# A change to a kernel

A Trainium2 kernel in raw Bass. Each change is traced through the code before it is run; then its result is given, and at the end why.

## The inputs

From the reference program:

~~~python
kernel_name = 'mk_gps_d2_gnn_r32_aa2be9'
~~~

The reference program's inputs, by name, type and shape:

~~~text
x: float32 [3125, 256]
src: int32 [50000]
dst: int32 [50000]
edge_type_8: int32 [50000]
L0_gnn_weight: float32 [8, 256, 256]
L0_gnn_h_bias: float32 [256]
L0_gnn_loop_weight: float32 [256, 256]
L0_mix_t: float32 [4]
L0_mix_w_qkv: float32 [256, 384]
L0_mix_mem_kv: float32 [2, 4, 32, 4]
L0_mix_w_out: float32 [128, 256]
L0_mix_b_out: float32 [256]
L0_mix_g_out: float32 [256]
L0_mix_g_pre: float32 [256]
L0_ffn_Wg: float32 [256, 8]
L0_ffn_bg: float32 [8]
L0_ffn_bias: float32 [8]
L0_ffn_W1: float32 [8, 256, 512]
L0_ffn_b1: float32 [8, 512]
L0_ffn_W2: float32 [8, 512, 256]
L0_ffn_b2: float32 [8, 256]
L1_gnn_comps: float32 [3, 8, 4]
L1_gnn_bases: float32 [3, 4, 256, 256]
L1_gnn_roots: float32 [3, 256, 256]
L1_gnn_biases: float32 [3, 256]
L1_mix_w_qkv: float32 [256, 1536]
L1_mix_w_out: float32 [512, 256]
L1_mix_b_out: float32 [256]
L1_ffn_Wr: float32 [256, 8]
L1_ffn_br: float32 [8]
L1_ffn_ln_g: float32 [8, 256]
L1_ffn_ln_b: float32 [8, 256]
L1_ffn_W1: float32 [8, 256, 1024]
L1_ffn_b1: float32 [8, 1024]
L1_ffn_W2: float32 [8, 1024, 256]
L1_ffn_b2: float32 [8, 256]
~~~

## The kernel

This version passes the check below. Parts that the changes do not touch are left out, as marked.

~~~python
import concourse.bass as bass
from concourse import mybir
from contextlib import ExitStack
F32 = mybir.dt.float32
I32 = mybir.dt.int32
ALU = mybir.AluOpType
ACT = mybir.ActivationFunctionType
X = mybir.AxisListType.X
NODES, D = 3125, 256
P = 125
T = NODES // P
U = 5
TI = T // U
KC = D // 128
R = 8
EDGES = 50000
EC = EDGES // P
GROUP = 256
GROUPS = (EDGES + T * (GROUP - 1)) // GROUP
GS = 4
GROUPS = -(-GROUPS // GS) * GS
GU = 8
GR = GROUPS // GU
CH = GROUP // 128
COLS = GROUPS * CH
OS = 8
OL = 6
PADC = OS * CH
NE = 8
SLOT = 256
SLOTS = (2 * NODES + NE * (SLOT - 1)) // SLOT
SLOTS += SLOTS % 2
EPS = 1e-5
SCU = 8
HEAD = 8
HEAD_DMA = 16
class Chain:
    def __init__(self, eng, sem):
        self.eng, self.sem, self.n, self.base = eng, sem, 0, 0
    def __call__(self, ins):
        self.step(ins)
        self.wait()
    def step(self, ins):
        ins.then_inc(self.sem, 1)
        self.n += 1
    def wait(self):
        self.eng.wait_ge(self.sem, self.n)
    def loop(self, i, steps):
        self.base = self.n
        self.n = self.base + i * steps
    def end(self, rounds, steps):
        self.n = self.base + rounds * steps
def gps_block(nc, x_in, src, dst, etype, w0, hb0, wl0, t0, wqkv0, memkv, wout0, bout0, gout0, gpre0,
# ... lines 54 to 56 left out
    with ctx:
        def sb(name, shape, dt=F32):
            return ctx.enter_context(nc.sbuf_tensor(name, shape, dt))
        def sem(name):
            return ctx.enter_context(nc.semaphore(name))
        def dram(name, shape, dt=F32):
            return nc.dram_tensor(name, shape, dt, kind="Internal").ap()
# ... lines 64 to 74 left out
        hst = sb("hst", [P, 2, R, D])
        stage = sb("stage", [P, U, D])
        xT = sb("xT", [128, U, KC, P])
        G = sb("G", [128, GS, CH, D])
        wq0 = G[:, 0:KC, :, :].rearrange("p k c d -> p k (c d)")[:, :, 0:384]
        oh = sb("oh", [128, GS, CH, P])
        ohs = [oh[:, q] for q in range(GS)] + [xT[:, 1 + q] for q in range(OS - GS)]
        ohb = [0, GROUPS + GS, 2 * GROUPS + GS + OL]
        moe = sb("moe", [128, 5 * EC + T * 129])
        hT = moe[:, 0:2048].rearrange("p (j s) -> p j s", s=SLOT)
        xsr = [moe[:, 2048 + 512 * a:2560 + 512 * a].rearrange("p (a d) -> p a d", d=D) for a in range(2)]
        xsT = [moe[:, 3072 + 512 * a:3584 + 512 * a].rearrange("p (k s) -> p k s", s=SLOT) for a in range(2)]
        ysb = [moe[:, 4096 + 512 * a:4608 + 512 * a].rearrange("p (a d) -> p a d", d=D) for a in range(2)]
        ohT = moe[0:P, 4096:4608].rearrange("p (z c n) -> p z c n", z=2, n=128)
# ... lines 89 to 94 left out
        SA = [accb[0:P, EC * n:EC * (n + 1)] for n in range(9)]
# ... lines 96 to 101 left out
        typ = sb("typ", [128, COLS + PADC])
        dstl = sb("dstl", [128, COLS + PADC])
        inv = sb("inv", [128, COLS + PADC])
# ... lines 105 to 115 left out
        iota = sb("iota", [128, GROUPS + GU])
# ... lines 117 to 151 left out
        mcol = sm[:, 512:513]
        rden = sm[:, 513:514]
        dg = sm[:, 520:648]
        ctxs = sm[:, 648:776]
        ctxT = sm[:, 776:904]
        M0 = sm[:, 904:1160]
        tq = sb("tq", [128, 2, CH, R])
        dT = moe[:, 3584:4096].rearrange("p (j c) -> p j c", j=4)
        zer = moe[:, 5 * EC:5 * EC + 512]
        kt = hst[:, 0, 0:2, :].rearrange("p a d -> p (a d)")
        vt = hst[:, 0, 2:4, :].rearrange("p a d -> p (a d)")
        sqv = hst[:, 1, 0:4, :].rearrange("p a d -> p (a d)")
        M1 = moe[:, 0:1024].rearrange("p (j d) -> p j d", d=D)
        wqT = moe[:, 1024:2048].rearrange("p (k j c) -> p k j c", k=KC, j=4)
        pb = [ctx.enter_context(nc.psum_tensor(f"pb{i}", [128, 512], F32)) for i in range(8)]
# ... lines 167 to 182 left out
        s_xT = sem("s_xT")
        s_blk = sem("s_blk")
        s_eva = [sem(f"s_ev{j}") for j in range(6)]
        s_hst = [sem(f"s_hst{j}") for j in range(2)]
        s_pos = sem("s_pos")
        s_cst = sem("s_cst")
        s_sct = [sem(f"s_sct{j}") for j in range(2)]
        s_recl = sem("s_recl")
        s_srt = sem("s_srt")
        s_gix = sem("s_gix")
        s_G = [sem(f"s_G{j}") for j in range(GS)]
        s_ohs = sem("s_ohs")
        s_oh = sem("s_oh")
        s_oT = sem("s_oT")
        s_oC = sem("s_oC")
        s_iP = sem("s_iP")
        s_iv = sem("s_iv")
        s_sg = sem("s_sg")
        s_acc = sem("s_acc")
        s_kst = sem("s_kst")
        s_ktr = sem("s_ktr")
        s_kxT = sem("s_kxT")
        s_kmm = sem("s_kmm")
        s_kev = sem("s_kev")
        s_kss = sem("s_kss")
        s_krt = sem("s_krt")
        s_krc = sem("s_krc")
        s_kkk = sem("s_kkk")
# ... lines 211 to 227 left out
        s_mx = sem("s_mx")
        s_mh = sem("s_mh")
        s_ma = sem("s_ma")
        s_my = [sem(f"s_my{j}") for j in range(2)]
        s_mo = [sem(f"s_mo{j}") for j in range(2)]
# ... lines 233 to 235 left out
        s_cmbd = sem("s_cmbd")
# ... lines 237 to 247 left out
        def row(ap, n=128):
            return ap.partition_broadcast(n)
# ... lines 250 to 254 left out
        NEV = [0, 0, 0, 0, 0, 0]
# ... lines 256 to 258 left out
        PASSES = {}
        def tile_pass(name, nk, blocks):
            k = len(PASSES)
            inst = dict(k=k, nk=nk, blocks=blocks, ev=[NEV[j] for j in range(len(blocks))],
                        blk=sum(len(q["blocks"]) * T for q in PASSES.values()))
            for j in range(len(blocks)):
                NEV[j] += T
            PASSES[name] = inst
# ... lines 267 to 274 left out
        HSTN = {"gnn0": 0, "gnn1": 1, "gnn2": 2}
# ... lines 276 to 295 left out
            def transposes(i, s):
                t = i * U + s
                pe.wait_ge(s_stg, k0 + t + 1)
                if s >= 2:
                    pe.wait_ge(s_xT, HEAD + k0 + t - 1)
                else:
                    pe.wait_ge(s_xT, HEAD + k0 + i * U)
                for k in range(nk):
                    last = nc.tensor.transpose(pb[6 + s % 2][:, P * k:P * (k + 1)],
                                               stage[:, s, 128 * k:128 * (k + 1)], ident[0:P, 0:P])
                last.then_inc(s_trn, 1)
# ... lines 307 to 322 left out
        def pass_dve(dve, name, evac):
            q = PASSES[name]
            nb = len(q["blocks"])
            with dve.Fori(0, TI) as i:
                for s in range(U):
                    t = i * U + s
                    for j, (_, e) in enumerate(q["blocks"]):
                        if e == "v":
                            dve.wait_ge(s_blk, HEAD + q["blk"] + nb * t + j + 1)
                            evac(dve, i, s, j)
        def hx_free(eng, name, i, s):
            n = HSTN[name]
            per = (3, 2)[s % 2]
            eng.wait_ge(s_hst[s % 2], HEAD_DMA + 16 * (n * per * TI + per * i + s // 2))
        def hx_copy(eng, name, copy):
            def evac(e, i, s, j):
                hx_free(e, name, i, s)
                copy(hst[:, s % 2, 2 * j:2 * j + 2, :], pb[j][0:P, :].rearrange("p (a d) -> p a d", d=D))\
                    .then_inc(s_eva[j], 1)
            return evac
        def hx_store(sp, name):
            q = PASSES[name]
            with sp.Fori(0, TI) as i:
                for s in range(U):
                    for j in range(4):
                        sp.wait_ge(s_eva[j], HEAD + q["ev"][j] + i * U + s + 1)
                        sp.sem_inc(s_turn_sp, 1)
                    sp.dma_start(hx_v[bass.ds(i * U + s, 1), :, :, :].rearrange("a p r d -> (a p) r d"),
                                 hst[:, s % 2, :, :]).then_inc(s_hst[s % 2], 16)
        def hx_done(eng, name):
            n = HSTN[name] + 1
            for z, per in enumerate((3, 2)):
                eng.wait_ge(s_hst[z], HEAD_DMA + 16 * n * per * TI)
        H = [f0_w1.shape[2], f1_w1.shape[2]]
        MW = [(f0_w1, f0_b1, f0_w2, f0_b2, None, None), (f1_w1, f1_b1, f1_w2, f1_b2, f1_g, f1_b)]
        wreg = [tmpb, accb]
        NLOAD = [2, 4]
        def gnn_weights_sp(sp, n):
            for k in range(KC):
                sp.dma_start(tmpb[:, 1024 * k:1024 * (k + 1)].rearrange("p (b n) -> p b n", b=4),
                             bases[n].rearrange("b (k p) n -> k p b n", p=128)[k]).then_inc(s_w1l, 16)
                sp.dma_start(wcat[:, k, R * D:], roots[n].rearrange("(k p) n -> k p n", p=128)[k]).then_inc(s_w1l, 16)
        def mw1(n, z):
            return wreg[z][:, 0:2 * H[n]].rearrange("p (k h) -> p k h", k=KC)
        def mw2(n, z):
            return wreg[z][:, 2048:2048 + 2 * H[n]].rearrange("p (j d) -> p j d", d=D)
        def moe_sp(sp, n):
            w1, b1, w2, b2, g, b = MW[n]
            HC = H[n] // 128
# ... lines 372 to 374 left out
            def store(i, z):
                sp.wait_ge(s_mo[z], HEAD + n * SLOTS // 2 + i + 1)
                sp.dma_start(ys_d.rearrange("(m a p) d -> m p a d", p=128, a=2)[bass.ds(2 * i + z, 1)]
                             .rearrange("m p a d -> (m p) a d"), ysb[z]).then_inc(s_ys[z], 16)
            def load_rows(i, z):
                e = sp.value_load(eidr[0:1, n, bass.ds(2 * i + z, 1)], min_val=0, max_val=NE - 1)
                sp.dma_start(xsr[z], xs_d.rearrange("(m a p) d -> m p a d", p=128, a=2)[bass.ds(2 * i + z, 1)]
                             .rearrange("m p a d -> (m p) a d")).then_inc(s_ml[z], 16)
                sp.dma_start(par[0:HC, z, :], b1[bass.ds(e, 1)].rearrange("a (j p) -> (a j) p", p=128)).then_inc(s_ml[z], 16)
                if g is not None:
                    for m, v in enumerate((g, b)):
                        sp.dma_start(par[HC + 2 * m:HC + 2 * m + 2, z, :],
                                     v[bass.ds(e, 1)].rearrange("a (j p) -> (a j) p", p=128)).then_inc(s_ml[z], 16)
                sp.dma_start(mw1(n, z), w1[bass.ds(e, 1)].rearrange("a (k p) h -> (a p) k h", p=128)).then_inc(s_mw1[z], 16)
            def load_second(i, z):
                e = sp.value_load(eidr[0:1, n, bass.ds(2 * i + z, 1)], min_val=0, max_val=NE - 1)
                sp.dma_start(mw2(n, z), w2[bass.ds(e, 1)].rearrange("a (j p) d -> (a p) j d", p=128)).then_inc(s_mw2[z], 16)
                sp.dma_start(b2c[:, z, :], b2[bass.ds(e, 1)].rearrange("a d -> (a d)").partition_broadcast(128))\
                    .then_inc(s_mw2[z], 16)
# ... lines 394 to 400 left out
                    store(i, z)
                    load_second(i + 1, z)
            for z in range(2):
                store(SLOTS // 2 - 1, z)
        def bins(engine, first):
            return nc.values_load_multi_w_load_instructions(binr[0:1, bass.ds(first, GU)], [engine],
                                                            min_val=0, max_val=T - 1)[1]
        def groups(eng, body, first=0):
            with eng.Fori(first, GR) as i:
                for u in range(GU):
                    body(i, u)
            for u in range(GROUPS % GU):
                body(GR, u)
        def groups_beside(eng, n, body, beside):
            for u in range(GU):
                body(0, u)
                beside(0, u, True, False)
            with eng.Fori(1, T) as i:
                for u in range(GU):
                    body(i, u)
                    beside(i, u, True, n == 1)
            if n == 1:
                for u in range(GU):
                    beside(T, u, False, True)
            groups(eng, body, T)
        def gather_pool(pool, n):
            g = nc.gpsimd
            def rows(i, u):
                q, half = u % GS, u // GS
                at = n * GROUPS + i * GU + u
                if q == 0:
                    pool.wait_ge(s_sg, HEAD + at - GS)
                    g.tensor_copy(gixs[:, half, :, :], gid[:, bass.ds((i * GU + u) * CH, GS * CH)]
                                  .rearrange("p (a b) -> p a b", b=CH)).then_inc(s_gix, 1)
                    pool.wait_ge(s_gix, n * (GROUPS // GS) + i * 2 + half + 1)
                pool.wait_ge(s_sg, HEAD + at - GS + 1)
                pool.sem_inc(s_turn, 1)
                for c in range(CH):
# ... lines 439 to 457 left out
        def combine_pool(pool, n):
# ... lines 459 to 461 left out
            with pool.Fori(0, TI) as i:
                pool.wait_ge(s_cmbd, HEAD + n * T + i * U)
                for m in range(2):
                    g.tensor_copy(mix[:, m, :], pwi[:, m, bass.ds(i * U, U)]).then_inc(s_cix, 1)
                pool.wait_ge(s_cix, 2 * (n * TI + i) + 2)
                for s in range(U):
                    if s >= 2:
                        pool.wait_ge(s_cmbd, HEAD + n * T + i * U + s - 1)
                    pool.sem_inc(s_turn, 1)
                    for m in range(2):
# ... lines 472 to 474 left out
        def prefix_pe(pe, n, operand):
            pe.wait_ge(s_v2p, operand)
            nc.tensor.matmul(pb[7][0:P, 0:n], tri[0:P, 0:P], tot[:, 0:n], start=True, stop=True)
            nc.tensor.matmul(pb[6][0:P, 0:n], ones[0:P, 0:P], tot[:, 0:n], start=True, stop=True).then_inc(s_q, 1)
        def gather_pe(pe, n):
            banks = 4 if n == 0 else 2
            def invert_t(g, q):
                pe.wait_ge(s_oh, ohb[1] + g + 1)
                pe.wait_ge(s_oC, HEAD + g)
                for c in range(CH):
                    last = nc.tensor.transpose(pb[2][0:P, 128 * c:128 * (c + 1)], ohs[q][:, c, :], ident[:, :])
                last.then_inc(s_oT, 1)
            tiles = []
            def invert_m(g, z, g_u):
                b = tiles[g_u]
                pe.wait_ge(s_oC, HEAD + g + 1)
                pe.wait_ge(s_iv, HEAD + 3 * g)
                for c in range(CH):
                    last = nc.tensor.matmul(pb[3][:, R * c:R * (c + 1)], ohT[:, z, c, :],
                                            cnt[:, bass.ds(b, 1), :].rearrange("p a r -> p (a r)"), start=True, stop=True)
                last.then_inc(s_iP, 1)
            def sums(i, u):
                g = i * GU + u
                at = n * GROUPS + g
                q = u % GS
                if n == 1:
                    pe.wait_ge(s_ohs, g + 1)
                else:
                    pe.wait_ge(s_oh, ohb[n] + g + 1)
                pe.wait_ge(s_G[q], 16 * CH * (n * (GROUPS // GS) + i * 2 + u // GS + 1))
                pe.wait_ge(s_acc, HEAD + at - banks + 1)
                for c in range(CH):
                    last = nc.tensor.matmul(pb[u % banks][0:P, 0:D], ohs[u if n == 1 else q][:, c, :], G[:, q, c, :],
                                            start=(c == 0), stop=(c == CH - 1))
                if n == 0:
                    for c in range(CH):
                        last = nc.tensor.matmul(pb[4 + u % banks][0:P, 0:R], oh[:, q, c, :],
                                                toh[:, bass.ds(g * CH + c, 1), :].rearrange("p a r -> p (a r)"),
                                                start=(c == 0), stop=(c == CH - 1))
                last.then_inc(s_sg, 1)
                if n == 1:
                    invert_t(g + OL - 1, (u + OL - 1) % OS)
                    if u == 0:
                        tiles[:] = bins(mybir.EngineType.PE, g + OL - 2)
                    invert_m(g + OL - 2, u % 2, u)
            if n == 1:
                tiles[:] = bins(mybir.EngineType.PE, 0)
                invert_t(0, 0)
                for q in range(1, OL - 1):
                    invert_t(q, q)
                    invert_m(q - 1, (q - 1) % 2, q - 1)
            if n == 0:
                groups(pe, sums)
                return
            def beside(i, u, now, late):
                k = (n - 1) * T + i
                if now and u == 1:
                    pe.wait_ge(s_kst, k + 1)
                    for c in range(KC):
                        last = nc.tensor.transpose(pb[7][:, P * c:P * (c + 1)], stage[:, 0, 128 * c:128 * (c + 1)],
                                                   ident[0:P, 0:P])
                    last.then_inc(s_ktr, 1)
                if late and u in (3, 4):
                    pe.wait_ge(s_kkk, HEAD + i)
                    pe.wait_ge(s_kev, HEAD + i)
                    for h in (2 * (u - 3), 2 * (u - 3) + 1):
                        last = nc.tensor.matmul(pb[6][:, 128 * h:128 * (h + 1)], vt[:, 128 * h:128 * (h + 1)],
                                                kt[:, 128 * h:128 * (h + 1)], start=False, stop=False,
                                                skip_group_check=True)
                    if u == 4:
                        last.then_inc(s_dt, 1)
                if now and n == 1 and u in (3, 4, 5, 6):
                    if u == 3:
                        pe.wait_ge(s_kxT, k + 1)
                    pe.wait_ge((s_kkk, s_kev)[(u - 3) // 2], HEAD + i)
                    c, kv = (u - 3) % 2, (u - 3) // 2
                    last = nc.tensor.matmul(pb[4 + kv][0:P, :], xT[:, 0, c, :], wkv[:, c, 512 * kv:512 * (kv + 1)],
                                            start=(c == 0), stop=(c == KC - 1))
                    if c == KC - 1:
                        last.then_inc(s_kmm, 1)
                if now and n == 2 and u == 3:
                    pe.wait_ge(s_kxT, k + 1)
                    pe.wait_ge(s_kev, HEAD + k)
                    for c in range(KC):
                        last = nc.tensor.matmul(pb[3][0:P, 0:D], xT[:, 0, c, :], P1v[:, c, :],
                                                start=(c == 0), stop=(c == KC - 1))
                    last.then_inc(s_kmm, 1)
            groups_beside(pe, n, sums, beside)
        def moe_pe(pe, n):
            HC = H[n] // 128
            NL = 16 * NLOAD[n]
# ... lines 566 to 568 left out
            def transposes(i, z):
                pe.wait_ge(s_ml[z], b0 + NL * (i + 1))
                pe.wait_ge(s_mx, HEAD + n * SLOTS + 2 * i + z)
                for k in range(KC):
                    for a in range(2):
                        nc.tensor.transpose(pb[7][:, 256 * k + 128 * a:256 * k + 128 * (a + 1)],
                                            xsr[z][:, a, 128 * k:128 * (k + 1)], ident[:, :])
                nc.tensor.transpose(pb[6][:, 0:np_], par[0:np_, z, :], ident[0:np_, 0:np_]).then_inc(s_mt, 1)
            def tile(i, z, ahead):
                pe.wait_ge(s_mx, HEAD + n * SLOTS + 2 * i + z + 1)
                pe.wait_ge(s_mw1[z], 16 * (n * SLOTS // 2 + i + 1))
                for j in range(HC):
                    h0 = hb + HC * (2 * i + z) + j
                    pe.wait_ge(s_ma, HEAD + (h0 - 3 if j >= 4 else h0 - j))
                    for k in range(KC):
                        last = nc.tensor.matmul(pb[j % 4][:, 0:SLOT], mw1(n, z)[:, k, 128 * j:128 * (j + 1)],
# ... lines 585 to 590 left out
                for a in range(2):
                    for j in range(HC):
                        if a == 0:
                            pe.wait_ge(s_ma, HEAD + hb + HC * (2 * i + z) + j + 1)
                        last = nc.tensor.matmul(pb[4 + z][:, D * a:D * (a + 1)],
                                                hT[:, j, 128 * a:128 * (a + 1)], mw2(n, z)[:, j, :],
# ... lines 597 to 604 left out
        def moe_act(act, n):
            HC = H[n] // 128
            hb = (0, SLOTS * (H[0] // 128))[n]
            ac = nc.scalar
            act.wait_ge(s_v2a, (5, 6)[n])
            ac.activation(pw[:, 1, :], pw[:, 1, :], ACT.Exp).then_inc(s_a2v, 1)
            act.wait_ge(s_rt, n + 1)
            with act.Fori(0, TI) as i:
                for s in range(U):
                    act.wait_ge(s_dfr, HEAD + n * T + U * i)
                    ac.activation(stage[:, s, :], xn[:, bass.ds(i * U + s, 1), :].rearrange("p a d -> p (a d)"),
                                  ACT.Copy).then_inc(s_dsp, 1)
            with act.Fori(0, SLOTS // 2) as i:
                for z in range(2):
                    for j in range(HC):
# ... lines 620 to 622 left out
                        ac.activation(hT[:, j, :], pb[j % 4][:, 0:SLOT], (ACT.Relu, ACT.Gelu)[n],
                                      bias=parT[:, z, j:j + 1]).then_inc(s_ma, 1)
        def NEVQ(name, j=0):
            return PASSES[name]["ev"][j] + T
# ... lines 627 to 639 left out
        def prefix(dve, ch, n, size, shift, q):
            v = nc.vector
            dve.sem_inc(s_v2p, 1)
            dve.wait_ge(s_q, q)
            ch(v.tensor_scalar(tti[:, 0:n], pb[6][0:P, 0:n], float(size - 1), None, ALU.add))
            ch(v.tensor_scalar(tti[:, 0:n], tti[:, 0:n], shift, None, ALU.arith_shift_right))
            ch(v.tensor_copy(tt[:, 0:n], tti[:, 0:n]))
            ch(v.tensor_tensor_scan(bs[:, 0:n], ones[0:P, 0:n], tt[:, 0:n], 0.0, ALU.mult, ALU.add))
            ch(v.tensor_tensor(bs[:, 0:n], bs[:, 0:n], tt[:, 0:n], ALU.subtract))
            ch(v.scalar_tensor_tensor(off[:, 0:n], bs[:, 0:n], float(size), pb[7][0:P, 0:n], ALU.mult, ALU.add))
        def gather_dve(dve, n):
            v = nc.vector
            banks = 4 if n == 0 else 2
            def onehots(g, q):
                for c in range(CH):
                    col = g * CH + c
                    if n == 2:
                        last = v.tensor_scalar(oh[:, q, c, :], iota[:, 0:P], dstl[:, bass.ds(col, 1)],
                                               inv[:, bass.ds(col, 1)], ALU.is_equal, ALU.mult)
                    else:
                        last = v.tensor_scalar(ohs[q][:, c, :], iota[:, 0:P], dstl[:, bass.ds(col, 1)], None, ALU.is_equal)
                last.then_inc(s_oh, 1)
            def invert(g, z):
                v.tensor_tensor(tq[:, z, :, :], typ[:, bass.ds(g * CH, CH)].unsqueeze(2).to_broadcast([128, CH, R]),
                                iota[:, 0:R].unsqueeze(1).to_broadcast([128, CH, R]), ALU.is_equal).then_inc(s_iv, 1)
                dve.wait_ge(s_iP, HEAD + g + 1)
                dve.wait_ge(s_iv, HEAD + 3 * g + 1)
                v.tensor_tensor(tq[:, z, :, :], tq[:, z, :, :], pb[3][:, 0:CH * R].rearrange("p (c r) -> p c r", r=R), ALU.mult)\
                    .then_inc(s_iv, 1)
                dve.wait_ge(s_iv, HEAD + 3 * g + 2)
                v.tensor_reduce(inv[:, bass.ds(g * CH, CH)], tq[:, z, :, :], X, ALU.add).then_inc(s_iv, 1)
            tiles = []
            def add(i, u):
                g = i * GU + u
                if u == 0:
                    tiles[:] = bins(mybir.EngineType.DVE, g)
                b = tiles[u]
                dve.wait_ge(s_sg, HEAD + n * GROUPS + g + 1)
                dve.wait_ge(s_acc, HEAD + n * GROUPS + g)
                at = acc[:, bass.ds(b, 1), :].rearrange("p a d -> p (a d)")
                if n == 0:
                    ct = cnt[:, bass.ds(b, 1), :].rearrange("p a d -> p (a d)")
                    v.tensor_tensor(ct, ct, pb[4 + u % banks][0:P, 0:R], ALU.add)
                v.tensor_tensor(at, at, pb[u % banks][0:P, 0:D], ALU.add).then_inc(s_acc, 1)
                if n == 1:
                    onehots(g + OL, (u + OL) % OS)
                    invert(g + OL - 2, u % 2)
                else:
                    onehots(g + GS, u % GS)
            for q in range(OL if n == 1 else GS):
                onehots(q, q)
            if n == 1:
                for q in range(OL - 2):
                    invert(q, q % 2)
            if n == 0:
                groups(dve, add)
                return
            def beside(i, u, now, late):
                k = (n - 1) * T + i
                if now and n == 2 and u == 4:
                    dve.wait_ge(s_kmm, HEAD + 2 * T + i + 1)
                    xt = x[:, bass.ds(i, 1), :].rearrange("p a d -> p (a d)")
                    v.tensor_tensor(xt, pb[3][0:P, 0:D], xt, ALU.add).then_inc(s_kev, 1)
                if late and u == 0:
                    dve.wait_ge(s_sqk, 2 * i)
                    v.tensor_reduce(var[:, 8:16], sqv[:, 512:1024].rearrange("p (h d) -> p h d", d=64), X, ALU.add)\
                        .then_inc(s_kss, 1)
                    dve.wait_ge(s_kss, HEAD + 3 * i - 1)
                    v.tensor_scalar(var, var, 1.0 / 64, EPS, ALU.mult, ALU.add).then_inc(s_kss, 1)
                if late and u == 1:
                    dve.wait_ge(s_krt, i)
                    v.reciprocal(var, var).then_inc(s_krc, 1)
                    dve.wait_ge(s_krc, 2 * i - 1)
                    v.tensor_tensor(rkv, var[:, 0:8], var[:, 8:16], ALU.mult).then_inc(s_krc, 1)
                    dve.wait_ge(s_krc, 2 * i)
                    dve.wait_ge(s_dt, HEAD + i - 1)
                    v.tensor_tensor(kt.rearrange("p (h d) -> p h d", d=64),
                                    pb[4][0:P, :].rearrange("p (h d) -> p h d", d=64),
                                    rkv.unsqueeze(2).to_broadcast([P, 8, 64]), ALU.mult).then_inc(s_kkk, 1)
                if now and n == 1 and u == 6:
                    dve.wait_ge(s_sqk, 2 * i + 1)
                    v.tensor_reduce(var[:, 0:8], sqv[:, 0:512].rearrange("p (h d) -> p h d", d=64), X, ALU.add)\
                        .then_inc(s_kss, 1)
            groups_beside(dve, n, add, beside)
        def gather_act(act, n):
            ac = nc.scalar
            def onehot_t(g, z):
                act.wait_ge(s_oT, g + 1)
                act.wait_ge(s_iP, HEAD + g - 1)
                ac.activation(ohT[:, z, :, :], pb[2][0:P, 0:CH * 128].rearrange("p (c e) -> p c e", e=128), ACT.Copy)\
                    .then_inc(s_oC, 1)
            def scale(i, u):
                g = i * GU + u
                q = u % GS
                act.wait_ge(s_iv, HEAD + 3 * g + 3)
                for c in range(CH):
                    last = ac.activation(ohs[u][:, c, :], ohs[u][:, c, :], ACT.Copy, scale=inv[:, bass.ds(g * CH + c, 1)])
                last.then_inc(s_ohs, 1)
            def ahead(i, u):
                a = u + OL - 3
                if not isinstance(i, int) or i * GU + a < GROUPS:
                    scale(i + a // GU, a % GU)
                onehot_t(i * GU + u + OL - 1, (u + OL - 1) % 2)
            def beside(i, u, now, late):
                k = (n - 1) * T + i
                if late and u == 0:
                    act.wait_ge(s_kmm, HEAD + 2 * i)
                    act.wait_ge(s_dt, HEAD + i - 1)
                    ac.activation(vt, pb[5][0:P, :], ACT.Copy).then_inc(s_kev, 1)
                if now and u == 0:
                    act.wait_ge(s_ktr, HEAD + k)
                    ac.activation(stage[:, 0, :], xn[:, bass.ds(i, 1), :].rearrange("p a d -> p (a d)"), ACT.Copy)\
                        .then_inc(s_kst, 1)
                if late and u == 1:
                    act.wait_ge(s_kss, HEAD + 3 * i)
                    ac.activation(var, var, ACT.Sqrt).then_inc(s_krt, 1)
                if now and u == 2:
                    act.wait_ge(s_ktr, HEAD + k + 1)
                    act.wait_ge(s_kmm, HEAD + (2 * i if n == 1 else 2 * T + i))
                    ac.activation(xT[:, 0, :, :], pb[7][:, 0:KC * P].rearrange("p (k n) -> p k n", n=P), ACT.Copy)\
                        .then_inc(s_kxT, 1)
                if now and n == 1 and u in (5, 7):
                    kv = (u - 5) // 2
                    act.wait_ge(s_kmm, HEAD + 2 * i + kv + 1)
                    act.wait_ge(s_kss, HEAD + 3 * i)
                    ac.activation(sqv[:, 512 * kv:512 * (kv + 1)], pb[4 + kv][0:P, :], ACT.Square).then_inc(s_sqk, 1)
            if n == 1:
                for q in range(OL - 1):
                    onehot_t(q, q % 2)
                for q in range(OL - 3):
                    scale(0, q)
                groups_beside(act, n, ahead, beside)
            else:
                with act.Fori(0, T) as i:
                    for u in range(GU):
                        beside(i, u, True, False)
        def moe_dve(dve, ch, n):
            v = nc.vector
            name = ("gate0", "gate1")[n]
            HC = H[n] // 128
# ... lines 780 to 784 left out
            def evac(e, i, s, j):
                v.tensor_tensor(lg[:, bass.ds(i * U + s, 1), :].rearrange("p a e -> p (a e)"), pb[0][0:P, 0:NE], gb,
                                ALU.add).then_inc(s_eva[0], 1)
            pass_dve(dve, name, evac)
            dve.wait_ge(s_eva[0], HEAD + NEVQ(name))
            lj = lg[:, :, :].unsqueeze(2).to_broadcast([P, T, NE, NE])
            le = lg[:, :, :].unsqueeze(3).to_broadcast([P, T, NE, NE])
# ... lines 792 to 839 left out
            def outputs(i, z):
                dve.wait_ge(s_my[z], HEAD + n * SLOTS // 2 + i + 1)
                dve.wait_ge(s_ys[z], HEAD_DMA + 16 * (n * SLOTS // 2 + i))
                v.tensor_tensor(ysb[z], pb[4 + z][:, :].rearrange("p (a d) -> p a d", d=D),
                                b2c[:, z, :].unsqueeze(1).to_broadcast([128, 2, D]), ALU.add).then_inc(s_mo[z], 1)
# ... lines 845 to 957 left out
            def scatter(i, first):
                for z in range(2):
                    c = i * 2 * SCU + z * SCU
                    if not first:
                        pool.wait_ge(s_sct[z], 16 * SCU * i)
                    g.tensor_copy(scix[:, z, :], posi[:, bass.ds(c, SCU)]).then_inc(s_cst, 1)
                    g.tensor_copy(scrc[:, z, :, :], rec[:, bass.ds(c, SCU), :]).then_inc(s_cst, 1)
                    pool.wait_ge(s_cst, 4 * i + 2 * z + 2)
                    pool.sem_inc(s_turn, 1)
                    for m in range(SCU):
                        g.indirect_dma_start(rec_d, bass.IndirectOffsetOnAxis(scix[:, z, m:m + 1], axis=0),
                                             scrc[:, z, m, :], None).then_inc(s_sct[z], 16)
# ... lines 970 to 984 left out
        def _(pe):
# ... lines 986 to 988 left out
            def done(ins):
                ins.then_inc(s_q, 1)
# ... lines 991 to 1024 left out
            for j in range(4):
                pe.wait_ge(s_eva[j], HEAD + NEVQ("gnn2", j))
            for j in range(4):
                done(nc.tensor.matmul(pb[j // 2][:, D * (j % 2):D * (j % 2 + 1)], dT[:, j, :], wo1[:, j, :],
# ... lines 1029 to 1045 left out
            moe_pe(pe, 1)
        @block.scalar
        def _(act):
            ac = nc.scalar
            def square(src_, dst_):
                ac.activation(dst_, src_, ACT.Square).then_inc(s_sq, 1)
            for m in (s_xT, s_eva[1], s_eva[3], s_oC, s_ma, s_kev):
                act.sem_inc(m, HEAD)
            RA = [0]
            def root(o, count=None):
                act.wait_ge(s_rsv, (RA[0] if count is None else count) + 1)
                ac.activation(o, o, ACT.Sqrt).then_inc(s_rsa, 1)
                if count is None:
                    RA[0] += 1
            def ln_act(n):
                act.wait_ge(s_lnc, n + 1)
                square(tmp, xn[:, :, :])
                root(va)
            def tsrc(a):
                return lambda t: a[:, bass.ds(t, 1), :].rearrange("p a d -> p (a d)")
# ... lines 1066 to 1070 left out
            act.wait_ge(s_v2a, 1)
            ac.activation(tmp[:, :, 0:128], tmp[:, :, 0:128], ACT.Exp).then_inc(s_a2v, 1)
            act.wait_ge(s_v2a, 2)
            ac.activation(memk[:, :], memk[:, :], ACT.Exp)
            ac.activation(tmp[:, :, 128:256], tmp[:, :, 128:256], ACT.Exp).then_inc(s_a2v, 1)
            act.wait_ge(s_v2p, 7)
            act.wait_ge(s_v2a, 3)
# ... lines 1078 to 1100 left out
        def _(dve):
            ch = Chain(dve, s_vec)
            v = nc.vector
            AX = X
            def bt(a, n):
                return a.unsqueeze(2).to_broadcast([a.shape[0], a.shape[1], n])
            def btm(a, n):
                return a.unsqueeze(1).to_broadcast([a.shape[0], n, a.shape[1]])
            RS = [0]
            def rsq(o, scale, eps, lo=None, mul=1.0, count=None):
                k = RS[0] if count is None else count
                if lo is None:
                    v.tensor_scalar(o, o, scale, eps, ALU.mult, ALU.add).then_inc(s_rsv, 1)
                else:
                    v.tensor_scalar(o, o, lo, None, ALU.max).then_inc(s_rsv, 1)
                dve.wait_ge(s_rsa, k + 1)
                ch(v.reciprocal(o, o))
                if mul != 1.0:
                    ch(v.tensor_scalar(o, o, mul, None, ALU.mult))
                if count is None:
                    RS[0] += 1
            def ln(n):
                ch(v.tensor_reduce(mu, x[:, :, :], AX, ALU.add))
                ch(v.tensor_scalar(mu, mu, 1.0 / D, None, ALU.mult))
                v.tensor_tensor(tmp, x[:, :, :], bt(mu, D), ALU.subtract).then_inc(s_lnc, 1)
                dve.wait_ge(s_sq, SQ[n])
                ch(v.tensor_reduce(va, xn[:, :, :], AX, ALU.add))
                rsq(va, 1.0 / D, EPS)
                v.tensor_tensor(xn[:, :, :], tmp, bt(va, D), ALU.mult).then_inc(s_ln, 1)
                dve.wait_ge(s_ln, n + 1)
            SQ = [1, 4, 5, 6]
            for m in [s_eva[0], s_eva[2], s_eva[4], s_eva[5], s_acc, s_mx, s_cmbd, s_iv, s_kss, s_kkk] + s_mo:
                dve.sem_inc(m, HEAD)
            dve.wait_ge(s_edge, 48)
            dve.wait_ge(s_const, 2)
            dst_f, typ_f, bin_f, posf, t1, t2, gof = SA[3], SA[4], SA[5], SA[6], SA[7], SA[8], SA[1]
            ch.step(v.tensor_copy(dst_f, SA[1].bitcast(I32)))
            ch.step(v.tensor_copy(typ_f, SA[2].bitcast(I32)))
# ... lines 1139 to 1237 left out
            def mix0_evac(e, i, s, j):
                v.tensor_tensor(tmp[:, bass.ds(i * U + s, 1), :].rearrange("p a d -> p (a d)"), pb[0][0:P, 0:D],
                                bc[0:P, 1, :], ALU.add).then_inc(s_eva[0], 1)
# ... lines 1241 to 1302 left out
_INS = ['x', 'src', 'dst', 'edge_type_8', 'L0_gnn_weight', 'L0_gnn_h_bias', 'L0_gnn_loop_weight', 'L0_mix_t',
# ... lines 1304 to 1308 left out
def kernel(**inputs):
# ... lines 1310 to 1315 left out
    for name in _INS:
        a = _np.ascontiguousarray(inputs[name])
        arrays[f"in_{name}_dram"] = a
        args.append(nc.dram_tensor(f"in_{name}_dram", a.shape, _mybir.dt.from_np(a.dtype), kind="ExternalInput").ap())
    args.append(nc.dram_tensor("out_dram", (3125, 256), _mybir.dt.float32, kind="ExternalOutput").ap())
# ... lines 1321 to 1324 left out
~~~

## The check

Each version is built for the chip and then run in the instruction-level simulator with its race detector on. The run must end, and the outputs must be finite and agree with the reference within bounds. A version can fail by a data race, a semaphore race, a deadlock, NaN or inf, wrong values, a read of memory that it has not written, or a refusal by the build. The simulator fills memory that was never written with NaN and refuses most reads of bytes that still belong to an earlier tile. The race detector takes semaphore waits and drains, with what follows from them, as order. Queue order serves between TensorE's matmuls and transposes, except in the row-tile case below; on another engine it does not order a compute instruction's write after an earlier compute instruction's read, whatever the distance. It also counts as data races, when nothing orders them, two engines on one PSUM bank and 32-partition quadrant, reads included; two matmuls from different row tiles of one tiling mode into one bank and quadrant; and two Pool instructions in which different Q7 cores both read or both write the same 16 partitions, the cores being counted from each operand's start partition. A wait on an engine's compute instruction covers its earlier compute instructions. Most reads of SBUF or PSUM bytes last written under another tensor's name are refused, padding included.

## Change 1, to the kernel above

~~~diff
--- before.py
+++ after.py
@@ -25,7 +25,7 @@
 COLS = GROUPS * CH
 OS = 8
 OL = 6
-PADC = OS * CH
+PADC = 3 * OS * CH
 NE = 8
 SLOT = 256
 SLOTS = (2 * NODES + NE * (SLOT - 1)) // SLOT
@@ -78,8 +78,8 @@
         G = sb("G", [128, GS, CH, D])
         wq0 = G[:, 0:KC, :, :].rearrange("p k c d -> p k (c d)")[:, :, 0:384]
         oh = sb("oh", [128, GS, CH, P])
-        ohs = [oh[:, q] for q in range(GS)] + [xT[:, 1 + q] for q in range(OS - GS)]
-        ohb = [0, GROUPS + GS, 2 * GROUPS + GS + OL]
+        ohs = [oh[:, q, :, :] for q in range(GS)] + [xT[:, 1 + q, :, :] for q in range(OS - GS)]
+        ohb = [0, GROUPS + GS, GROUPS + GS + OL]
         moe = sb("moe", [128, 5 * EC + T * 129])
         hT = moe[:, 0:2048].rearrange("p (j s) -> p j s", s=SLOT)
         xsr = [moe[:, 2048 + 512 * a:2560 + 512 * a].rearrange("p (a d) -> p a d", d=D) for a in range(2)]
@@ -155,7 +155,10 @@
         ctxs = sm[:, 648:776]
         ctxT = sm[:, 776:904]
         M0 = sm[:, 904:1160]
-        tq = sb("tq", [128, 2, CH, R])
+        tq = sb("tq", [128, CH, R])
+        dsts = sb("dsts", [128, GU * CH])
+        typs = sb("typs", [128, GU * CH])
+        invs = sb("invs", [128, GU * CH])
         dT = moe[:, 3584:4096].rearrange("p (j c) -> p j c", j=4)
         zer = moe[:, 5 * EC:5 * EC + 512]
         kt = hst[:, 0, 0:2, :].rearrange("p a d -> p (a d)")
@@ -191,12 +194,12 @@
         s_srt = sem("s_srt")
         s_gix = sem("s_gix")
         s_G = [sem(f"s_G{j}") for j in range(GS)]
-        s_ohs = sem("s_ohs")
         s_oh = sem("s_oh")
         s_oT = sem("s_oT")
         s_oC = sem("s_oC")
         s_iP = sem("s_iP")
         s_iv = sem("s_iv")
+        s_col = sem("s_col")
         s_sg = sem("s_sg")
         s_acc = sem("s_acc")
         s_kst = sem("s_kst")
@@ -404,7 +407,9 @@
                 store(SLOTS // 2 - 1, z)
         def bins(engine, first):
             return nc.values_load_multi_w_load_instructions(binr[0:1, bass.ds(first, GU)], [engine],
-                                                            min_val=0, max_val=T - 1)[1]
+                                                            min_val=0, max_val=T - 1,
+                                                            skip_runtime_bounds_check_because="a count of the T - 1 "
+                                                            "tiles after the first")[1]
         def groups(eng, body, first=0):
             with eng.Fori(first, GR) as i:
                 for u in range(GU):
@@ -479,16 +484,14 @@
         def gather_pe(pe, n):
             banks = 4 if n == 0 else 2
             def invert_t(g, q):
-                pe.wait_ge(s_oh, ohb[1] + g + 1)
-                pe.wait_ge(s_oC, HEAD + g)
                 for c in range(CH):
                     last = nc.tensor.transpose(pb[2][0:P, 128 * c:128 * (c + 1)], ohs[q][:, c, :], ident[:, :])
                 last.then_inc(s_oT, 1)
             tiles = []
-            def invert_m(g, z, g_u):
-                b = tiles[g_u]
-                pe.wait_ge(s_oC, HEAD + g + 1)
-                pe.wait_ge(s_iv, HEAD + 3 * g)
+            def invert_m(g, z, b, first=False):
+                pe.wait_ge(s_oC, g + 1)
+                if not first:
+                    pe.wait_ge(s_iv, g)
                 for c in range(CH):
                     last = nc.tensor.matmul(pb[3][:, R * c:R * (c + 1)], ohT[:, z, c, :],
                                             cnt[:, bass.ds(b, 1), :].rearrange("p a r -> p (a r)"), start=True, stop=True)
@@ -498,7 +501,9 @@
                 at = n * GROUPS + g
                 q = u % GS
                 if n == 1:
-                    pe.wait_ge(s_ohs, g + 1)
+                    if u == 0:
+                        tiles[:] = bins(mybir.EngineType.PE, g + 3)
+                    invert_m(g + 3, (u + 3) % 2, tiles[u])
                 else:
                     pe.wait_ge(s_oh, ohb[n] + g + 1)
                 pe.wait_ge(s_G[q], 16 * CH * (n * (GROUPS // GS) + i * 2 + u // GS + 1))
@@ -513,16 +518,14 @@
                                                 start=(c == 0), stop=(c == CH - 1))
                 last.then_inc(s_sg, 1)
                 if n == 1:
-                    invert_t(g + OL - 1, (u + OL - 1) % OS)
-                    if u == 0:
-                        tiles[:] = bins(mybir.EngineType.PE, g + OL - 2)
-                    invert_m(g + OL - 2, u % 2, u)
+                    invert_t(g + 4, (u + 4) % OS)
             if n == 1:
                 tiles[:] = bins(mybir.EngineType.PE, 0)
+                pe.wait_ge(s_oh, ohb[1] + OL)
                 invert_t(0, 0)
-                for q in range(1, OL - 1):
-                    invert_t(q, q)
-                    invert_m(q - 1, (q - 1) % 2, q - 1)
+                for q in range(3):
+                    invert_m(q, q % 2, tiles[q], q == 0)
+                    invert_t(q + 1, q + 1)
             if n == 0:
                 groups(pe, sums)
                 return
@@ -650,47 +653,66 @@
         def gather_dve(dve, n):
             v = nc.vector
             banks = 4 if n == 0 else 2
-            def onehots(g, q):
+            def onehots(g, q, sem_=None):
                 for c in range(CH):
+                    if n == 1:
+                        last = v.tensor_scalar(ohs[q][:, c, :], iota[:, 0:P], dsts[:, q * CH + c:q * CH + c + 1], None,
+                                               ALU.is_equal)
+                        continue
                     col = g * CH + c
                     if n == 2:
                         last = v.tensor_scalar(oh[:, q, c, :], iota[:, 0:P], dstl[:, bass.ds(col, 1)],
                                                inv[:, bass.ds(col, 1)], ALU.is_equal, ALU.mult)
                     else:
-                        last = v.tensor_scalar(ohs[q][:, c, :], iota[:, 0:P], dstl[:, bass.ds(col, 1)], None, ALU.is_equal)
-                last.then_inc(s_oh, 1)
-            def invert(g, z):
-                v.tensor_tensor(tq[:, z, :, :], typ[:, bass.ds(g * CH, CH)].unsqueeze(2).to_broadcast([128, CH, R]),
-                                iota[:, 0:R].unsqueeze(1).to_broadcast([128, CH, R]), ALU.is_equal).then_inc(s_iv, 1)
+                        last = v.tensor_scalar(oh[:, q, c, :], iota[:, 0:P], dstl[:, bass.ds(col, 1)], None, ALU.is_equal)
+                last.then_inc(sem_ or s_oh, 1)
+            def stage_round(to, array, i, count):
+                v.tensor_copy(to[:, :], array[:, bass.ds(i * GU * CH, GU * CH)]).then_inc(s_col, 1)
+                dve.wait_ge(s_col, count)
+            def invert(g, q):
                 dve.wait_ge(s_iP, HEAD + g + 1)
-                dve.wait_ge(s_iv, HEAD + 3 * g + 1)
-                v.tensor_tensor(tq[:, z, :, :], tq[:, z, :, :], pb[3][:, 0:CH * R].rearrange("p (c r) -> p c r", r=R), ALU.mult)\
-                    .then_inc(s_iv, 1)
-                dve.wait_ge(s_iv, HEAD + 3 * g + 2)
-                v.tensor_reduce(inv[:, bass.ds(g * CH, CH)], tq[:, z, :, :], X, ALU.add).then_inc(s_iv, 1)
+                for c in range(CH):
+                    k = q * CH + c
+                    last = v.scalar_tensor_tensor(tq[:, c, :], iota[:, 0:R], typs[:, k:k + 1], pb[3][:, R * c:R * (c + 1)],
+                                                  ALU.is_equal, ALU.mult, accum_out=invs[:, k:k + 1])
+                last.then_inc(s_iv, 1)
+            def keep(i):
+                v.tensor_copy(inv[:, bass.ds(i * GU * CH, GU * CH)], invs[:, :])
             tiles = []
             def add(i, u):
                 g = i * GU + u
+                if n == 1:
+                    if u == 5:
+                        stage_round(typs, typ, i + 1, 2 + 2 * i + 2)
+                    invert(g + 3, (u + 3) % GU)
+                    if u == 4:
+                        dve.wait_ge(s_iv, g + 4)
+                        keep(i)
                 if u == 0:
                     tiles[:] = bins(mybir.EngineType.DVE, g)
                 b = tiles[u]
+                dve.wait_ge(s_acc, HEAD + n * GROUPS + g)
                 dve.wait_ge(s_sg, HEAD + n * GROUPS + g + 1)
-                dve.wait_ge(s_acc, HEAD + n * GROUPS + g)
                 at = acc[:, bass.ds(b, 1), :].rearrange("p a d -> p (a d)")
                 if n == 0:
                     ct = cnt[:, bass.ds(b, 1), :].rearrange("p a d -> p (a d)")
                     v.tensor_tensor(ct, ct, pb[4 + u % banks][0:P, 0:R], ALU.add)
-                v.tensor_tensor(at, at, pb[u % banks][0:P, 0:D], ALU.add).then_inc(s_acc, 1)
+                last = v.tensor_tensor(at, at, pb[u % banks][0:P, 0:D], ALU.add)
                 if n == 1:
-                    onehots(g + OL, (u + OL) % OS)
-                    invert(g + OL - 2, u % 2)
+                    if u == 2:
+                        stage_round(dsts, dstl, i + 1, 2 + 2 * i + 1)
+                    onehots(g + OL, (u + OL) % OS, s_acc)
                 else:
+                    last.then_inc(s_acc, 1)
                     onehots(g + GS, u % GS)
+            if n == 1:
+                stage_round(dsts, dstl, 0, 1)
+                stage_round(typs, typ, 0, 2)
             for q in range(OL if n == 1 else GS):
                 onehots(q, q)
             if n == 1:
-                for q in range(OL - 2):
-                    invert(q, q % 2)
+                for q in range(3):
+                    invert(q, q)
             if n == 0:
                 groups(dve, add)
                 return
@@ -721,25 +743,21 @@
                     v.tensor_reduce(var[:, 0:8], sqv[:, 0:512].rearrange("p (h d) -> p h d", d=64), X, ALU.add)\
                         .then_inc(s_kss, 1)
             groups_beside(dve, n, add, beside)
+            if n == 1 and GROUPS % GU:
+                dve.wait_ge(s_iv, GROUPS + 3)
+                keep(GR)
         def gather_act(act, n):
             ac = nc.scalar
-            def onehot_t(g, z):
-                act.wait_ge(s_oT, g + 1)
-                act.wait_ge(s_iP, HEAD + g - 1)
-                ac.activation(ohT[:, z, :, :], pb[2][0:P, 0:CH * 128].rearrange("p (c e) -> p c e", e=128), ACT.Copy)\
-                    .then_inc(s_oC, 1)
-            def scale(i, u):
-                g = i * GU + u
-                q = u % GS
-                act.wait_ge(s_iv, HEAD + 3 * g + 3)
-                for c in range(CH):
-                    last = ac.activation(ohs[u][:, c, :], ohs[u][:, c, :], ACT.Copy, scale=inv[:, bass.ds(g * CH + c, 1)])
-                last.then_inc(s_ohs, 1)
-            def ahead(i, u):
-                a = u + OL - 3
-                if not isinstance(i, int) or i * GU + a < GROUPS:
-                    scale(i + a // GU, a % GU)
-                onehot_t(i * GU + u + OL - 1, (u + OL - 1) % 2)
+            def ahead(g, u):
+                act.wait_ge(s_oT, g + 5)
+                last = ac.activation(ohT[:, u % 2, :, :], pb[2][0:P, 0:CH * 128].rearrange("p (c e) -> p c e", e=128),
+                                     ACT.Copy)
+                if not isinstance(g, int) or -2 <= g < GROUPS - 2:
+                    q = (u + 2) % OS
+                    for c in range(CH):
+                        last = ac.activation(ohs[q][:, c, :], ohs[q][:, c, :], ACT.Copy,
+                                             scale=invs[:, q * CH + c:q * CH + c + 1])
+                last.then_inc(s_oC, 1)
             def beside(i, u, now, late):
                 k = (n - 1) * T + i
                 if late and u == 0:
@@ -764,11 +782,9 @@
                     act.wait_ge(s_kss, HEAD + 3 * i)
                     ac.activation(sqv[:, 512 * kv:512 * (kv + 1)], pb[4 + kv][0:P, :], ACT.Square).then_inc(s_sqk, 1)
             if n == 1:
-                for q in range(OL - 1):
-                    onehot_t(q, q % 2)
-                for q in range(OL - 3):
-                    scale(0, q)
-                groups_beside(act, n, ahead, beside)
+                for g in range(-4, 0):
+                    ahead(g, g)
+                groups_beside(act, n, lambda i, u: ahead(i * GU + u, u), beside)
             else:
                 with act.Fori(0, T) as i:
                     for u in range(GU):
@@ -1049,7 +1065,7 @@
             ac = nc.scalar
             def square(src_, dst_):
                 ac.activation(dst_, src_, ACT.Square).then_inc(s_sq, 1)
-            for m in (s_xT, s_eva[1], s_eva[3], s_oC, s_ma, s_kev):
+            for m in (s_xT, s_eva[1], s_eva[3], s_ma, s_kev):
                 act.sem_inc(m, HEAD)
             RA = [0]
             def root(o, count=None):
@@ -1129,7 +1145,7 @@
                 v.tensor_tensor(xn[:, :, :], tmp, bt(va, D), ALU.mult).then_inc(s_ln, 1)
                 dve.wait_ge(s_ln, n + 1)
             SQ = [1, 4, 5, 6]
-            for m in [s_eva[0], s_eva[2], s_eva[4], s_eva[5], s_acc, s_mx, s_cmbd, s_iv, s_kss, s_kkk] + s_mo:
+            for m in [s_eva[0], s_eva[2], s_eva[4], s_eva[5], s_acc, s_mx, s_cmbd, s_kss, s_kkk] + s_mo:
                 dve.sem_inc(m, HEAD)
             dve.wait_ge(s_edge, 48)
             dve.wait_ge(s_const, 2)
~~~

### Trace

1. The hunks in order.
 - `PADC` goes from 16 to 48, which widens `typ`, `dstl` and `inv`.
 - `ohs` gets full slices, and `ohb[2]` goes from 450 to `GROUPS + GS + OL`.
 - `tq` loses its z axis. New `dsts`, `typs` and `invs` have 16 columns each.
 - `s_ohs` is removed and `s_col` added.
 - `bins` gets a keyword that skips the runtime bounds check.
 - PE: `invert_t` loses two waits. `invert_m` loses HEAD and now stands at the start of `sums`, at lead 3. `invert_t` moves to lead 4. The prelude changes.
 - DVE: in n == 1 the one-hots read `dsts`, and those in the loop increment `s_acc`. `invert` becomes two `scalar_tensor_tensor` with `accum_out`. `stage_round` and `keep` are new.
 - ACT: `onehot_t` and `scale` merge into `ahead`.
 - The HEAD starts of `s_oC` and `s_iv` go.

2. Constants. GROUPS = (50000 + 25*255)//256 = 220, already a multiple of 4. GR = 27, the tail has 4 groups, and COLS = 440. After the change `dstl`, `typ` and `inv` have 488 columns.

3. Does `s_oh` still add up? Pass 0 gives 4 + 220 = 224. Pass 1 now adds only the six one-hots before the loop, so 230. `ohb = [0, 224, 230]`, and pass 2 waits for 231 + g, which matches. `s_acc` in pass 1 still gets one increment per group, now on the last one-hot, so `HEAD + n * GROUPS + g` keeps its meaning and also covers the add before it.

4. PE prelude and start. `pe.wait_ge(s_oh, ohb[1] + OL)` waits for 230, reached only after DVE's pass-0 adds, which read pb[2] and pb[3]. Pass 0's reads of those banks are therefore done.
 - `invert_t(0)` gives s_oT 1, and `ahead(-4)` waits for 1 and gives s_oC 1.
 - `invert_m(0)` waits for s_oC 1, and `invert(0)` gives s_iv 1.
 - `invert_t(1)` leads to `ahead(-3)`, s_oC 2. `invert_m(1)` waits for s_oC 2 and s_iv 1.
 - `invert_t(2)` leads to `ahead(-2)`, which scales group 0; s_oC 3. `invert_m(2)` waits for s_oC 3 and s_iv 2. `invert_t(3)` follows.
 - `sums(0)` calls `invert_m(3)`, waiting for s_oC 4 (`ahead(-1)`) and s_iv 3 (DVE's three early inverts). No cycle appears.

5. The removed waits one by one.
 - `invert_t` lost its `s_oC` wait, which guarded pb[2]. `invert_t(g+4)` follows `invert_m(g+3)`, which waits for s_oC >= g+4, so ACT has read group g+3 out of pb[2].
 - It also lost its `s_oh` wait. Group g+4 >= 6 is written in `add(g-2)`, raising `s_acc` to HEAD+220+g-1. `sums` waits for `HEAD + at - banks + 1` = HEAD+219+g, exactly that value, before `invert_t`.
 - ACT lost its `s_iP` wait, which guarded ohT. `ahead(g)` overwrites the half read by `invert_m(g+2)`. s_oT >= g+5 comes from a transpose issued after `invert_m(g+3)`, and TensorE matmuls complete in program order, as the Trainium skill states in its TensorE page.

6. Is `invs` ready when ACT scales without an `s_iv` wait? `ahead(g)` scales group g+2 and needs s_iv >= g+3. Its s_oT wait follows PE's `pe.wait_ge(s_iv, g)` with g+3, which is that value. For `ahead(-2)`, `invert_t(2)` came after s_iv >= 1, enough for group 0. The transpose of group g+2 read its unscaled one-hot earlier, because s_oT is already g+5.

7. Does `sums(g)` use a scaled one-hot without `s_ohs`? Its `invert_m(g+3)` waits for s_oC >= g+4, reached by `ahead(g-1)`, which scaled group g+1. Group g was scaled one step earlier. The last groups: `ahead(216)` and `ahead(217)` scale 218 and 219, and the guard `g < GROUPS - 2` stops the rest. The copy into `ohT` then remains `last` for s_oC.

8. DVE staging: is there a write after read on one queue?
 - `dsts` is rewritten at u = 2. The previous read is the one-hot of u = 1, which increments `s_acc`. `add(i, 2)` waits for that `s_acc` value before `stage_round`, so it is ordered.
 - `typs` is rewritten at u = 5. Its last read is `invert` at u = 4, followed by `dve.wait_ge(s_iv, g + 4)`. s_iv counts 3 + g + 1 there, so this is exact.
 - `keep(i)` reads `invs` at u = 4, after that wait. Slot 0 is rewritten at u = 5, but `stage_round`'s wait on `s_col` stands between and covers `keep`.
 - s_col runs 1, 2, then 2i+3 at u = 2 and 2i+4 at u = 5, matching the counts passed.

9. Slot indices. At u = 0, 1 the one-hots are slots 6 and 7 of round i. From u = 2 they are slots 0 to 5 of round i+1, the round just staged. Inverts use slots 3 to 7 for u = 0..4 and slots 0 to 2 of the new round for u = 5..7. Both agree.
 In the tail, i = 27 and u = 2 stages columns 448..463, inside 488. The final `keep` waits for s_iv 223 (3 + 220) and writes columns 432..447, which pass 2 prefetches up to group 223. Slot 7 holds group 215's old finite value and is not summed.

10. Are the pad columns written? `dstl` 452..463 are newly read. The lines that fill the pad are left out, so this stays open. These values reach one-hots of groups past the end, which no sum uses, but an unwritten read there would still fail.

11. Slot reuse across engines. One-hot g+6 overwrites the slot of group g-2 after s_sg for group g, so matmul, transpose and scale have finished. The accumulator write to `invs` for g+3 follows s_iP, hence s_oC >= g+4, hence the scale of g-5. `tq` is rewritten after a chain through s_iP and s_iv. pb[3] is rewritten only after s_iv >= g.

12. Is the new instruction legal? `scalar_tensor_tensor` has `iota` in SBUF and pb[3] in PSUM, so only one PSUM tensor. The scalar column `typs` starts at partition 0 like the rest. The sum over R of (iota == type) * count gives the old `tensor_reduce` value, provided the accumulator adds. The Trainium skill does not say which operation the accumulator of this form uses; no printed line contradicts a sum.

13. Does `beside` form a cycle with the shorter leads? In each round ACT runs `ahead(u)` and then `beside(u)`. `sums(u+1)` needs `ahead(u)`, which precedes that `beside`. ACT at u = 5 waits for PE's u = 4 matmul, already issued. DVE at u = 6 waits for ACT's u = 5 square, and ACT reaches it after `sums(5)`. DVE's late u = 1 waits on ACT's late u = 1, which needs only `sums` of that u. Nothing waits backwards.

14. `bins` on PE reads g+3..g+10, at most 226, below the earlier 227. `tiles[u]` is then group g+3. The builder keyword cannot be judged from the printed lines. Space growth is about half a KiB; the total cannot be formed.

15. Weighing. The riskiest new access is `accum_out` into `invs`, read by ACT with no direct wait; `pe.wait_ge(s_iv, g)` ahead of the transpose that ACT awaits closes it. What stays open is the unseen pad fill and the accumulator operation, besides the builder keyword and the space total of step 14. The forecast is a pass.

Verdict before the run: it passes the check (chance of passing: 82 in 100).

### Result

The version passed the check.

## Why change 1 passed

A near version deadlocked:

~~~text
DeadlockException: Deadlock detected!
simulate(): machine quiescent with 5 timeline(s) still parked — deadlock:
  Core 0: PE waits for DVE, DVE waits for PE.
  The program has branches, so an instruction said to be still to come may never run.
  Core 0: PE is stuck at I-3732 (EventSemaphore, just before kernel.py:512): s_oh (Sem137) is 234 and must be >= 451. DVE I-8375 (TensorScalarPtr, kernel.py:664) would add 1, but comes 3 instructions after I-9973, where DVE is stuck; 27 more instructions would add to it.
[cut]
~~~

From that version to this one:

~~~diff
--- before.py
+++ after.py
@@ -80,5 +80,5 @@
         oh = sb("oh", [128, GS, CH, P])
         ohs = [oh[:, q, :, :] for q in range(GS)] + [xT[:, 1 + q, :, :] for q in range(OS - GS)]
-        ohb = [0, GROUPS + GS, 2 * GROUPS + GS + OL]
+        ohb = [0, GROUPS + GS, GROUPS + GS + OL]
         moe = sb("moe", [128, 5 * EC + T * 129])
         hT = moe[:, 0:2048].rearrange("p (j s) -> p j s", s=SLOT)
~~~

The change cuts pass 1's increments of `s_oh`. Before, every group's one-hots raised it. Now `onehots(g + OL, (u + OL) % OS, s_acc)` sends the in-loop ones to `s_acc`, and only the six before the loop still raise `s_oh`.

The count is therefore 4 + 220 = 224 after pass 0 and 230 after pass 1. Pass 2's wait, `pe.wait_ge(s_oh, ohb[n] + g + 1)`, needs a base of 230, which `ohb = [0, GROUPS + GS, GROUPS + GS + OL]` gives.

The near version kept `2 * GROUPS + GS + OL` = 450. Its message fits: PE needs 451, while `s_oh` stands at 234, which is 230 plus pass 2's four one-hots before its loop. The next increment comes in `add`, after DVE's wait. The message says DVE waits for PE without naming the semaphore; likely it is `s_sg` for pass 2's first group.

The rule comes from the code: a wait's base is to be counted from the increments that earlier passes really make, plus any start such as `HEAD`. The removed ordering waits are carried by chains, such as `pe.wait_ge(s_iv, g)` before the transpose that ACT awaits.

On a chip. No chip run of this version is shown, and a pass in the simulator leaves that open.

The trace in hindsight. The forecast was right. Step 3 decided it: it recounted `s_oh` as 224, 230 and a first pass-2 wait of 231, the very count the near version gets wrong.

Step 10 is false where it says of columns 452..463 "These values reach one-hots of groups past the end". The last one-hot in pass 1 is group 219 + 6 = 225, columns 450 and 451, so 452..463 are only copied into `dsts`.

Step 13 is false where it says that ACT's late u = 1 "needs only `sums` of that u". ACT also runs `act.wait_ge(s_kss, HEAD + 3 * i)` there, a count that DVE reaches in its late u = 0. DVE issues that before its own late u = 1, so there is still no cycle.

Step 10's open pad fill and step 12's open accumulator operation rested on left-out lines and a guess. The pass settles the first for the simulator, as it does the builder keyword in step 14; of the second it shows only that `accum_out` gives the right value here.

To carry over. When a change moves some of a pass's increments to another semaphore, recount the first semaphore's total at the start of each later pass and compare it with the base constant in every later wait.
